# A change to a kernel

A Trainium2 kernel in raw Bass for eight cores. Each change is traced through the code before it is run; then its result is given, and at the end why.

## The inputs

From the reference program:

~~~python
kernel_name = 'mk_adaln_d1_jaxref_2048_691d61'
~~~

The reference program's inputs, by name, type and shape, before any split over the cores:

~~~text
L0_attn_x: float32 [4, 2048, 2048]
L0_attn_Wq: float32 [2048, 2048]
L0_attn_Wk: float32 [2048, 2048]
L0_attn_Wv: float32 [2048, 2048]
L0_attn_Wg: float32 [2048, 48]
L0_attn_Wo: float32 [2048, 2048]
L0_ffn_w_gating: float32 [2, 2048, 8192]
L0_ffn_w_linear: float32 [8192, 2048]
L0_c: float32 [4, 2048]
L0_wmod: float32 [2048, 12288]
~~~

## The kernel

This version passes the check below. Parts that the changes do not touch are left out, as marked.

~~~python
import numpy as np
import ml_dtypes
import concourse.bass as bass
import concourse.mybir as mybir
from concourse.bass_utils import run_bass_kernel_spmd
F32 = mybir.dt.float32
BF16 = mybir.dt.bfloat16
U8 = mybir.dt.uint8
ALU = mybir.AluOpType
AF = mybir.ActivationFunctionType
AX = mybir.AxisListType
BF = ml_dtypes.bfloat16
H, HD, D, NT, OT = 16, 128, 2048, 2048, 1024
NDC = 16
NHC = 64
KAPPA = float(HD) ** -0.5
INVIS = -2097152.0
THR_MIN = -1048576.0
CUR = 4194304.0
KEEP = 2.0 ** 127
EPS = 1e-5
def _cmp_row(b):
    return 32 * (b // 8) + 16 + b % 8
def _blocks(s):
    own = [2 * j + s for j in range(8)]
    oth = [2 * j for j in range(8)] if s == 1 else [15] + [2 * j - 1 for j in range(1, 8)]
    return own, oth
def _perm_ids(s):
    own, oth = _blocks(s)
    return np.concatenate([np.arange(b * 128, b * 128 + 128) for b in own + oth])
def _consts_for_parity(s):
    perm = _perm_ids(s)
# ... lines 33 to 37 left out
    c["cosk"] = np.tile(ck, (2, 1)).astype(BF)
# ... lines 39 to 56 left out
    Z = np.zeros((128, 128), np.float32)
# ... lines 58 to 60 left out
    c["tri"] = (KEEP * (tk <= tq).astype(np.float32)).astype(BF)
    return c
MOD_ORDER = [x for dc in range(16) for x in (16 + dc, dc)] + list(range(32, 96))
def _stage(ins):
    x = np.asarray(ins["L0_attn_x"], dtype=np.float32)
    def f32(n):
        return np.asarray(ins[n], np.float32)
    qkv = np.stack([f32("L0_attn_W" + n).reshape(16, 128, 16, 128) for n in "qkv"])
    wm = f32("L0_wmod").reshape(16, 128, 96, 128)[:, :, MOD_ORDER, :]
# ... lines 70 to 82 left out
    for core in range(8):
# ... lines 84 to 90 left out
        m["cT"] = np.ascontiguousarray(f32("L0_c")[b].reshape(16, 128).T)
        maps.append(m)
    return maps
def _slots():
    out = []
    for g in range(2):
        c0 = 4 * g
        for o in (0, 8):
            out.append((g, [(o + c0, 0, 512, 0)]))
        for o in (0, 8):
            out.append((g, [(o + c0 + 1, 128, 384, 0), (o + c0 + 3, 384, 128, 384)]))
        out.append((g, [(c0 + 2, 256, 256, 0), (8 + c0 + 2, 256, 256, 256)]))
        if g == 1:
            for o in (0, 8):
                for c in range(4):
                    out.append((g, [(o + c, 0, 512, 0)]))
    return out
SLOTS = _slots()
NSL = len(SLOTS)
LAST_OF_G = {max(i for i, s in enumerate(SLOTS) if s[0] == g): g for g in range(2)}
BAND = {5 * g + k: [(jl, a, 8 * a + jl) for jl, a in b]
        for g in range(2) for k, b in enumerate([[(0, 0)], [(0, 1)], [(1, 0), (3, 0)],
                                                 [(1, 1), (3, 1)], [(2, 0), (2, 1)]])}
BSEQ = {p: k for k, p in enumerate(sorted(BAND))}
TRI_SEQ = {p: k for k, p in enumerate(p for p in sorted(BAND) if BAND[p][0][1] == 0)}
PV_AT = {4: [("W", 0), ("W", 1), ("W", 2), ("W", 3)], 5: [("W", 4), ("D", 0), ("D", 1)],
         6: [("D", 2), ("D", 3)], 7: [("D", 4)],
         9: [("W", 5), ("W", 6)], 10: [("W", 7), ("W", 8), ("W", 9)],
         11: [("D", 5), ("D", 6)], 12: [("D", 7), ("D", 8)], 13: [("D", 9), ("D", 10)],
         14: [("D", 11), ("D", 12)], 15: [("D", 13)], 16: [("D", 14)], 17: [("D", 15)],
         18: [("D", 16)], 19: [("D", 17)]}
G_END = {0: 7, 1: 19}
PV_FIRST = {3: [("W", 0), ("W", 1)], 4: [("W", 2), ("W", 3)], 5: [("W", 4)],
            7: [("D", 0), ("D", 1)], 8: [("D", 2), ("D", 3), ("D", 4)],
            10: [("W", 5), ("W", 6)], 11: [("W", 7), ("W", 8), ("W", 9)],
            12: [("D", 5), ("D", 6)], 13: [("D", 7), ("D", 8)], 14: [("D", 9), ("D", 10)],
            15: [("D", 11), ("D", 12)], 16: [("D", 13), ("D", 14)], 17: [("D", 15)],
            18: [("D", 16)], 19: [("D", 17)]}
G_END_FIRST = {0: 8, 1: 19}
MASK_AT = {}
for _p in range(NSL):
    MASK_AT.setdefault((2, 3, 4, 4, 5, 6, 7, 8)[_p] if _p < 8 else _p, []).append(_p)
MASK_FIRST = {5: [0], 6: [1, 2], 7: [3, 4], 8: [5, 6, 7, 8]}
MASK_FIRST.update({p: [p] for p in range(9, NSL)})
NP, NM = 8, 8
N_MM = {"Q": 16, "K": 16, "V": 64}
COST = {"Q": 1.0, "K": 1.0, "V": 0.26}
LATE_V = [("V", H - 1, 1), ("V", H - 1, 3)]
LATE_SLOTS = 5
def _long_tiles(h):
    n = h + 1
    if n == H:
        return LATE_V
    qk = [("Q", n, 0), ("Q", n, 1), ("K", n, 0), ("K", n, 1), ("K", n, 2), ("K", n, 3)]
    if n == H - 1:
        return qk + [("V", n, 0), ("V", n, 2)]
    return qk + [("V", n, 0), ("V", n, 1), ("V", n, 2), ("V", n, 3)]
def _small_at(h):
    n = h + 1
    at = {1 if h < H - 1 else LATE_SLOTS + 1: [("VC", h, 0)], 11: [("OT", h, 0)]}
    if h < 12:
        at[3 if h else 8] = [("MG", h, 0)]
        at[9 if h else 12] = [("MG", h, 1)]
    if h == 0:
        at[3] = [("T", 0, 0), ("T", 0, 1)]
    if h >= 1:
        at[5] = [("OT", h - 1, 1)]
    if n < H:
        at[14] = [("SC", n, 0)]
        at[17] = [("T", n, 0), ("T", n, 1)]
    return at
MG_OF = [("MG", c * 24 // 64 // 2, c * 24 // 64 % 2) for c in range(64)]
MG_BLOCKS = {t: [c for c in range(64) if MG_OF[c] == t] for t in MG_OF}
def _pace(h):
    tiles = _long_tiles(h)
    slow = 2 if h == H - 2 else 1
    costs = [COST[t[0]] * (slow if t[0] == "V" else 1) for t in tiles for _ in range(N_MM[t[0]])]
    ends = [int(x) for x in np.cumsum([N_MM[t[0]] for t in tiles])]
    total = sum(costs)
    nsl = NSL if h < H - 1 else LATE_SLOTS
    counts, done_at, i, acc = [], {}, 0, 0.0
    for p in range(NSL):
        n0 = i
        while i < len(costs) and (acc < total * (p + 1) / nsl - 1e-6 or p >= nsl - 1):
            acc += costs[i]
            i += 1
        counts.append(i - n0)
        done_at[p] = [t for t, en in zip(tiles, ends) if n0 < en <= i]
    return counts, done_at
PACE = [_pace(h) for h in range(H)]
SMALL = [_small_at(h) for h in range(H)]
START_TILES = [("Q", 0, 0), ("Q", 0, 1), ("K", 0, 0), ("K", 0, 1), ("K", 0, 2), ("K", 0, 3),
               ("V", 0, 0), ("V", 0, 1), ("GT", 0, 0), ("V", 0, 2), ("V", 0, 3),
               ("SC", 0, 0)]
PE_ORDER = list(START_TILES)
for _h in range(H):
    for _p in range(NSL):
        PE_ORDER.append(("S", _h, _p))
        PE_ORDER += SMALL[_h].get(_p, [])
        PE_ORDER += PACE[_h][1][_p]
PE_ORDER.append(("OT", H - 1, 1))
F_TILES = [t for t in PE_ORDER if t[0] != "S"]
F_NO = {t: i for i, t in enumerate(F_TILES)}
ACT_KINDS = ("Q", "K", "V", "VC", "OT", "T", "GT", "SC")
DVE_KINDS = ("MG", "SC")
ACT_NO, DVE_NO = {}, {}
for _t in F_TILES:
    if _t[0] in ACT_KINDS:
        ACT_NO[_t] = len(ACT_NO) + 1
    if _t[0] in DVE_KINDS:
        DVE_NO[_t] = len(DVE_NO) + 1
START_BANK = {("K", 0, 0): 0, ("K", 0, 1): 1, ("K", 0, 2): 2, ("K", 0, 3): 3,
              ("Q", 0, 0): 4, ("Q", 0, 1): 5}
F_BANK, F_BEFORE = {}, {}
_kf, _ks, _held = 0, 0, {}
for _t in PE_ORDER:
    if _t in START_BANK:
        F_BANK[_t] = START_BANK[_t]
    elif _t[0] in ("Q", "K", "V"):
        F_BANK[_t] = 6 + _kf % 2
        _kf += 1
    else:
        F_BANK[_t] = 4 + _ks % 2
        _ks += 1
    F_BEFORE[_t] = _held.get(F_BANK[_t])
    _held[F_BANK[_t]] = _t
def _rope_pos(h):
    at = {}
    for p in range(NSL):
        for t in PACE[h][1][p]:
            if t[0] in "QK" and t[2] % 2 == 1:
                at.setdefault(min(p + 2, NSL - 1), []).append(
                    0 if t[0] == "Q" else 1 + t[2] // 2)
    return at
WO_EARLY, WO_FROM = 6, 12
WO_COUNT = [0 if p < WO_FROM else WO_EARLY * 16 * (p - WO_FROM + 1) // (NSL - WO_FROM)
            - WO_EARLY * 16 * (p - WO_FROM) // (NSL - WO_FROM) for p in range(NSL)]
_cum = [sum(WO_COUNT[:p + 1]) for p in range(NSL)]
WO_DONE = {p: [u for u in range(WO_EARLY) if (_cum[p - 1] if p else 0) < 16 * (u + 1) <= _cum[p]]
           for p in range(NSL)}
_ot = F_BANK[("OT", H - 1, 1)]
WO_BANK = [6 + u % 2 if u < 8 else (9 - _ot, _ot, 6, 7)[u % 4] for u in range(32)]
WO_PRIOR = [max([v for v in range(u) if WO_BANK[v] == WO_BANK[u]], default=None) for u in range(32)]
STAT_AT = {}
_v = 0
for _u in range(8, 32):
    STAT_AT[_u] = []
    for _ in range(2):
        if _v <= _u - 2:
            STAT_AT[_u].append(_v)
            _v += 1
STAT_AT[32] = list(range(_v, 32))
UP_ORDER = [(hc, hf) for hf in range(2) for hc in range(4)] + \
           [(hc, hf) for hc in range(4, NHC) for hf in range(2)]
UP_NO = {u: k for k, u in enumerate(UP_ORDER)}
MOD_SLOT = [i % 8 for i in range(32)] + [(0, 1, 8, 9)[i % 4] for i in range(64)]
MOD_AFTER = {3: 0, 6: 1, 9: 2, 12: 3, 15: 4}
MOD_VAL, MOD_PRIOR = [], []
_cnt, _lastin = {}, {}
for _i, _s in enumerate(MOD_SLOT):
    _cnt[_s] = _cnt.get(_s, 0) + 16
    MOD_VAL.append(_cnt[_s])
    MOD_PRIOR.append(_lastin.get(_s))
    _lastin[_s] = _i
def build_nc():
    nc = bass.Bass("TRN2", target_bir_lowering=False)
    def din(name, shape, dt=F32):
        return nc.dram_tensor(name, list(shape), dt, kind="ExternalInput").ap()
    xtok = din("xtok", (NT, D))
    xoT = din("xoT", (128, NDC, OT))
    wqkv = din("wqkv", (H, 128, 3, NDC, 128))
    wo = din("wo", (NDC, 128, NDC, 128))
    wg = din("wg", (128, NDC, 48))
    wu = din("wu", (NHC, 128, 2, NDC, 128))
    wl = din("wl", (NDC, 128, NHC, 128))
    wmod = din("wmod", (96, 128, NDC, 128))
    cT = din("cT", (128, 16))
    cos_c = din("cosk", (128, NT), BF16)
    sin_c = din("sink", (128, NT), BF16)
    ident_c = din("ident", (128, 128), BF16)
    am_c = din("ameans", (128, 256), BF16)
    cmpadd_c = din("cmpadd", (128, 256), BF16)
    curadd_c = din("curadd", (128, 256), BF16)
    swam_c = din("swam", (128, 1024), BF16)
    tri_c = din("tri", (128, 128), BF16)
    outT = nc.dram_tensor("outT", [D, OT], F32, kind="ExternalOutput").ap()
    x2_dr = nc.dram_tensor("x2_dr", [128, NDC, OT], F32, kind="Internal").ap()
    sem = nc.alloc_semaphore
    c0_ld, c1_ld, wg_ld = sem("c0_ld"), sem("c1_ld"), sem("wg_ld")
    x_ld = [sem(f"x_ld{i}") for i in range(4)]
    wm_ld = [sem(f"wm_ld{i}") for i in range(10)]
    w_ld = [[sem(f"w_ld{i}_{k}") for k in range(3)] for i in range(2)]
    sw_ld = [sem(f"sw_ld{i}") for i in range(2)]
    wo_ld = [sem(f"wo_ld{i}") for i in range(NDC)]
    xo_ld = [sem(f"xo_ld{i}") for i in range(NDC)]
    wu_ld = [sem(f"wu_ld{i}") for i in range(4)]
    wl_ld = [sem(f"wl_ld{i}") for i in range(8)]
    x2r_ld = [sem(f"x2r_ld{i}") for i in range(2)]
    out_st = [sem(f"out_st{i}") for i in range(2)]
    x2_st = sem("x2_st")
    silu_e, silu_rdy = sem("silu_e"), sem("silu_rdy")
    dve_ln, st_rdy, act_ln, rs_rdy, nm_rdy = (
        sem("dve_ln"), sem("st_rdy"), sem("act_ln"), sem("rs_rdy"), sem("nm_rdy"))
    xn_rdy, xt_full, xt_evA, xt_evV = sem("xn_rdy"), sem("xt_full"), sem("xt_evA"), sem("xt_evV")
    gm_done, mod_ev, hsc_rdy, gate_e, gate_rdy = (
        sem("gm_done"), sem("mod_ev"), sem("hsc_rdy"), sem("gate_e"), sem("gate_rdy"))
    init_rdy = sem("init_rdy")
    f_full, f_evA, f_evV = sem("f_full"), sem("f_evA"), sem("f_evV")
    s_full, p_rdy, p_used = sem("s_full"), sem("p_rdy"), sem("p_used")
    pw_rdy, pw_used, tri_k = sem("pw_rdy"), sem("pw_used"), sem("tri_k")
    m_rdy, pm_rdy = sem("m_rdy"), sem("pm_rdy")
    o_done, cmp_rdy, cmb, cmb_k = sem("o_done"), sem("cmp_rdy"), sem("cmb"), sem("cmb_k")
    rope_mul, rope_done, kc_rdy = sem("rope_mul"), sem("rope_done"), sem("kc_rdy")
    pc_rdy, rank_k, tin_rdy = sem("pc_rdy"), sem("rank_k"), sem("tin_rdy")
# ... lines 305 to 312 left out
    AMAX = 210688
    arena = nc.alloc_sbuf_tensor("ARENA", [128, AMAX], U8)
    PS = nc.alloc_psum_tensor("PS", [128, 8, 512], F32)
    def V_(off, shape, dt):
        per = int(np.prod(shape[1:])) * mybir.dt.size(dt)
        assert off % 32 == 0 and off + per <= AMAX, (off, per)
        ap = arena[0:shape[0], off:off + per].bitcast(dt)
        if len(shape) > 2:
            names = [f"d{i}" for i in range(1, len(shape))]
            ap = ap.rearrange("p (" + " ".join(names) + ") -> p " + " ".join(names),
                              **{n: shape[i + 1] for i, n in enumerate(names)})
        return ap
    A, B, C, DD = 0, 65536, 131072, 163840
    hT = V_(A, [128, NDC, NT], BF16)
# ... lines 327 to 363 left out
    PW = V_(SC0 + 10496, [128, 4, 2, 128], BF16)
    SM = SC0 + 12800
# ... lines 366 to 378 left out
    XN_OFF = [B + 12288, B + 16384, B + 20480, B + 57472]
    xn = [V_(o, [128, D], BF16) for o in XN_OFF]
    WM_OFF = [DD + 16384 + 4096 * i for i in range(4)] + [B + 45184, B + 28672, B + 49280, B + 53376]
    WM_OFF += [C + 12288, C + 28672]
    wm_sb = [V_(o, [128, NDC, 128], BF16) for o in WM_OFF]
    WO_OFF = [DD + 16384, DD + 20480, A, A + 4096] + [A + 4096 * dc for dc in range(4, NDC)]
# ... lines 385 to 398 left out
    WL_OFF = [DD + 8192 * i for i in range(4)] + [C + 8192 * i for i in range(4)]
    wl_sb = [V_(o, [128, 32, 128], BF16) for o in WL_OFF]
    x2r = V_(SC0, [128, 2, OT], F32)
    def act_at(hc):
        return act_lo[:, hc, :] if hc < 32 else act_hi[:, hc - 32, :]
    def bank(b):
        return PS[:, b, :]
    OALL = PS[:, 0:4, :]
    NF = len(F_TILES)
    def sync_program(e):
        e.dma_start(out=csb, in_=cT).then_inc(c0_ld, 16)
        e.dma_start(out=ident, in_=ident_c).then_inc(c0_ld, 16)
        def load_x(t):
            if t >= 4:
                e.wait_ge(xn_rdy, t - 3)
            e.dma_start(out=x_sb[:, t % 4, :], in_=xtok[t * 128:(t + 1) * 128, :]
                        ).then_inc(x_ld[t % 4], 16)
# ... lines 416 to 421 left out
        def load_xo(dc):
            e.dma_start(out=x2[:, dc, :], in_=xoT[:, dc, :]).then_inc(xo_ld[dc], 16)
        def swap(p):
            h, i = p // 3, p % 3
            second = ("Q", h, 1) if i == 0 else ("K", h, 2 * i - 1)
            e.wait_ge(f_evA, ACT_NO[second])
            if p >= 2:
                e.wait_ge(rope_done, p - 1)
            e.dma_start(out=swp[0:64, p % 2, :], in_=raw[64:128, p % 2, :]
                        ).then_inc(sw_ld[p % 2], 16)
            e.dma_start(out=swp[64:128, p % 2, :], in_=raw[0:64, p % 2, :]
                        ).then_inc(sw_ld[p % 2], 16)
# ... lines 434 to 441 left out
        for dc in range(3, 6):
            load_xo(dc)
        e.wait_ge(s_full, NSL * (H - 1))
        load_xo(6)
        e.wait_ge(s_full, NSL * H)
        load_xo(7)
        load_xo(8)
# ... lines 449 to 459 left out
        def load_x2r(dc):
            if dc >= 2:
                e.wait_ge(out_st[dc % 2], 16 * (dc // 2))
            e.dma_start(out=x2r[:, dc % 2, :], in_=x2_dr[:, dc, :]).then_inc(x2r_ld[dc % 2], 16)
# ... lines 464 to 472 left out
    def gpsimd_program(e):
        def load_mod(c):
            if c >= 36:
                e.wait_ge(f_full, F_NO[MG_OF[c - 36]] + 1)
            elif MOD_PRIOR[c] is not None:
                e.wait_ge(gm_done, MOD_PRIOR[c] + 1)
            e.dma_start(out=wm_sb[MOD_SLOT[c]], in_=wmod[c]).then_inc(wm_ld[MOD_SLOT[c]], 16)
        def load_qkv(h):
            for part in range(3):
                e.dma_start(out=wqkv_sb[:, h % 2, part], in_=wqkv[h, :, part]
                            ).then_inc(w_ld[h % 2][part], 16)
# ... lines 484 to 492 left out
        for h in range(H):
            for c in MG_BLOCKS.get(("MG", h, 0), ()):
                load_mod(32 + c)
            if h + 2 < H:
                e.wait_ge(f_full, F_NO[("V", h, 3)] + 1)
                load_qkv(h + 2)
            for c in MG_BLOCKS.get(("MG", h, 1), ()):
                load_mod(32 + c)
        def load_wo(dc):
            e.dma_start(out=wo_sb[dc], in_=wo[dc]).then_inc(wo_ld[dc], 16)
# ... lines 503 to 508 left out
        def load_up(hc):
            e.dma_start(out=wu_sb[:, hc % 4], in_=wu[hc]).then_inc(wu_ld[hc % 4], 16)
# ... lines 511 to 517 left out
        def load_down(u):
            dc, part = u // 2, u % 2
            e.dma_start(out=wl_sb[u % 8], in_=wl[dc, :, part * 32:(part + 1) * 32, :]
                        ).then_inc(wl_ld[u % 8], 16)
# ... lines 522 to 527 left out
        for u in range(4, 32):
            if u >= 8 and u % 2 == 0:
                e.wait_ge(wl_used, (u - 8) // 2 + 1)
            elif u >= 8:
                e.wait_ge(dn_ps, u - 7)
            load_down(u)
    def tensor_program(e):
        def bank_free(t):
            b = F_BEFORE[t]
            if b is not None and b[0] == "S":
                e.wait_ge(p_rdy, b[1] * NSL + b[2] + 1)
            if b in ACT_NO:
                e.wait_ge(f_evA, ACT_NO[b])
            if b in DVE_NO:
                e.wait_ge(f_evV, DVE_NO[b])
        def proj_tile(t):
            kind, n, i = t
            bank_free(t)
            part = 0 if kind == "Q" else 1
            e.wait_ge(w_ld[n % 2][part], 16 * (n // 2 + 1))
            for dc in range(NDC):
                mm = e.matmul(bank(F_BANK[t]), wqkv_sb[:, n % 2, part, dc, :],
                              hT[:, dc, i * 512:(i + 1) * 512],
                              start=(dc == 0), stop=(dc == NDC - 1))
                if dc == NDC - 1:
                    mm.then_inc(f_full, 1)
                yield mm
        def v_tile(t):
# ... lines 556 to 558 left out
            for k in range(4):
                c = 4 * i + k
                for dc in range(NDC):
                    mm = e.matmul(bank(F_BANK[t])[:, k * 128:(k + 1) * 128],
                                  hT[:, dc, c * 128:(c + 1) * 128],
                                  wqkv_sb[:, n % 2, 2, dc, :],
                                  start=(dc == 0), stop=(dc == NDC - 1))
                    if k == 3 and dc == NDC - 1:
                        mm.then_inc(f_full, 1)
                    yield mm
        def vc_tile(t):
            h = t[1]
            bank_free(t)
            e.wait_ge(f_evA, ACT_NO[("V", h, 3)])
            for c in range(16):
                mm = e.matmul(bank(F_BANK[t])[:, 0:128], am[:, 118 - _cmp_row(2 * c):246 - _cmp_row(2 * c)],
                              V_sb[:, h % 2, c, 0:128], start=(c == 0), stop=(c == 15))
                if c == 15:
                    mm.then_inc(f_full, 1)
                yield mm
        def ot_tile(t):
            _, h, g = t
            bank_free(t)
            for jl in range(4):
                e.wait_ge(cmb, 8 * h + 4 * g + jl + 1)
                mm = e.matmul(bank(F_BANK[t])[:, jl * 128:(jl + 1) * 128],
                              o_sb[:, g, jl, :], ident, start=True, stop=True)
                if jl == 3:
                    mm.then_inc(f_full, 1)
                yield mm
        def sc_tile(t):
            n = t[1]
            bank_free(t)
            e.wait_ge(kc_rdy, 2 * n + 2)
            for j in range(8):
                yield e.matmul(bank(F_BANK[t])[:, j * 32:(j + 1) * 32],
                               Q_sb[:, n % 2, j * 128:(j + 1) * 128], kcmp[:, n % 2, :],
                               start=(j == 0), stop=False)
            yield e.matmul(bank(F_BANK[t])[:, 0:256], ident, cmpadd,
                           start=False, stop=True).then_inc(f_full, 1)
        def t_tile(t):
            _, n, i = t
            bank_free(t)
            e.wait_ge(tin_rdy, 3 * n + 3)
            for k in range(4):
                mm = e.matmul(bank(F_BANK[t])[:, k * 128:(k + 1) * 128],
                              Tin[:, 4 * i + k, :], ident, start=True, stop=True)
                if k == 3:
                    mm.then_inc(f_full, 1)
                yield mm
        def mg_tile(t):
            bank_free(t)
            blocks = MG_BLOCKS[t]
            for k, c in enumerate(blocks):
                e.wait_ge(wm_ld[MOD_SLOT[32 + c]], MOD_VAL[32 + c])
                for dc in range(NDC):
                    mm = e.matmul(bank(F_BANK[t])[:, k:k + 1], wm_sb[MOD_SLOT[32 + c]][:, dc, :],
                                  silu[:, dc:dc + 1], start=(dc == 0), stop=(dc == NDC - 1))
                    if k == len(blocks) - 1 and dc == NDC - 1:
                        mm.then_inc(f_full, 1)
                    yield mm
        def wo_tile(u):
# ... lines 621 to 628 left out
            elif u == 8:
                e.wait_ge(p_rdy, NSL * H)
            else:
                e.wait_ge(f_evA, ACT_NO[("OT", H - 1, 1)])
# ... lines 633 to 640 left out
        TILE = {"Q": proj_tile, "K": proj_tile, "V": v_tile, "VC": vc_tile, "OT": ot_tile,
                "SC": sc_tile, "T": t_tile, "MG": mg_tile}
        def xt_tile(t):
            e.wait_ge(xn_rdy, t + 1)
            for i in range(4):
                b = 4 * t + i
                if b >= 6 and b % 2 == 0:
                    e.wait_ge(xt_evA, (b - 6) // 2 + 1)
                elif b >= 6:
# ... lines 650 to 656 left out
        def gemv(dc):
            if dc >= 2:
                e.wait_ge(mod_ev, 2 * (dc - 1))
            for a in range(2):
                c = 2 * dc + a
                e.wait_ge(wm_ld[MOD_SLOT[c]], MOD_VAL[c])
                for kc in range(NDC):
                    mm = e.matmul(bank(6 + dc % 2)[:, a:a + 1], wm_sb[MOD_SLOT[c]][:, kc, :],
                                  silu[:, kc:kc + 1], start=(kc == 0), stop=(kc == NDC - 1))
                mm.then_inc(gm_done, 1)
# ... lines 667 to 690 left out
        for t in START_TILES[6:]:
            if t[0] == "GT":
                bank_free(t)
                e.wait_ge(wg_ld, 16)
                for j in range(8):
                    for dc in range(NDC):
                        mm = e.matmul(bank(F_BANK[t])[:, j * 48:(j + 1) * 48],
                                      hT[:, dc, j * 128:(j + 1) * 128], wg_sb[:, dc, :],
                                      start=(dc == 0), stop=(dc == NDC - 1))
                mm.then_inc(f_full, 1)
            elif t[0] == "V":
                for _ in v_tile(t):
                    pass
            elif t[0] == "SC":
                e.wait_ge(c1_ld, 16 * 7)
                for _ in sc_tile(t):
                    pass
        def scores(h, p):
            g, segs = SLOTS[p]
            if p == 0:
                e.wait_ge(rope_done, 3 * h + 3)
            bank_free(("S", h, p))
            sb = bank(F_BANK[("S", h, p)])
            for n, (c, q0, wd, c0) in enumerate(segs):
                qs = slice(g * 512 + q0, g * 512 + q0 + wd)
                mm = e.matmul(sb[:, c0:c0 + wd], K_sb[:, h % 2, c * 128:(c + 1) * 128],
                              Q_sb[:, h % 2, qs], start=(n == 0), stop=(n == len(segs) - 1))
            mm.then_inc(s_full, 1)
        def pv_band(h, p):
            g = SLOTS[p][0]
            grp = 2 * h + g
            e.wait_ge(pw_rdy, 10 * h + BSEQ[p] + 1)
            if p == 0:
                e.wait_ge(f_evA, ACT_NO[("V", h, 3 if h < H - 1 else 2)])
                if h == 0:
                    e.wait_ge(init_rdy, 9)
            elif g == 1 and h == H - 1:
                e.wait_ge(f_evA, ACT_NO[("V", h, 3)])
            for jl, a, c in BAND[p]:
                if a == 0 and grp >= 1:
                    e.wait_ge(cmb, 4 * (grp - 1) + jl + 1)
                mm = e.matmul(bank(jl)[:, 129:258], PW[:, jl, a, :],
                              V_sb[:, h % 2, c + 4 * g, 0:129], start=(a == 0), stop=False)
            mm.then_inc(pw_used, 1)
        def pv(h, p):
            g, segs = SLOTS[p]
            gs = h * NSL + p
            e.wait_ge(pm_rdy, gs + 1)
            P = P_sb[gs % NP]
            for (c, q0, wd, c0) in segs:
                for k in range(wd // 128):
                    jl = q0 // 128 + k
                    mm = e.matmul(bank(jl)[:, 0:129], P[:, c0 + k * 128:c0 + (k + 1) * 128],
                                  V_sb[:, h % 2, c, 0:129], start=False, stop=False)
            mm.then_inc(p_used, 1)
            if p in LAST_OF_G:
                e.wait_ge(f_evA, ACT_NO[("VC", h, 0)])
                for jl in range(4):
                    e.matmul(bank(jl)[:, 258:386],
                             T_sb[:, h % 2, g * 512 + jl * 128:g * 512 + (jl + 1) * 128],
                             vcmp[:, h % 2, :], start=False, stop=True).then_inc(o_done, 1)
        def values(h, p):
            for kind, q in (PV_AT if h else PV_FIRST).get(p, ()):
                if kind == "W":
                    pv_band(h, q)
                else:
                    pv(h, q)
        def fillers(h):
            for t in _long_tiles(h):
                for mm in TILE[t[0]](t):
                    yield mm
            if h == H - 1:
                for u in range(WO_EARLY):
                    for mm in wo_tile(u):
                        yield mm
        for h in range(H):
            stream = fillers(h)
            for p in range(NSL):
                scores(h, p)
                if h >= 1:
                    values(h - 1, NSL + p)
                values(h, p)
                for t in SMALL[h].get(p, ()):
                    for _ in TILE[t[0]](t):
                        pass
                for _ in range(PACE[h][0][p] + (WO_COUNT[p] if h == H - 1 else 0)):
                    next(stream)
            for _ in stream:
                pass
        for p in range(NSL, NSL + 2):
            values(H - 1, p)
        for u in range(WO_EARLY, 8):
            for _ in wo_tile(u):
                pass
        for _ in ot_tile(("OT", H - 1, 1)):
            pass
        def stats(u):
            hf, dc = u // 16, u % 16
            e.wait_ge(x2b_rdy, u + 1)
            e.matmul(bank(hf), ones, x2b[:, u % 2, :], start=(dc == 0), stop=(dc == 15))
            e.wait_ge(sq_rdy, u + 1)
            e.matmul(bank(2 + hf), ones, sqr[:, u % 2, :], start=(dc == 0), stop=(dc == 15)
                     ).then_inc(sq_free, 1)
        for u in range(8, 32):
            for _ in wo_tile(u):
                pass
            for v in STAT_AT[u]:
                stats(v)
        for v in STAT_AT[32]:
            stats(v)
        for k, (hc, hf) in enumerate(UP_ORDER):
            e.wait_ge(wu_ld[hc % 4], 16 * (hc // 4 + 1))
            if k == 0:
                e.wait_ge(x2_rdy, 32)
                e.wait_ge(h2_rdy, 16)
            if k == 2:
                e.wait_ge(var_rdy, 2)
            if k == 4:
                e.wait_ge(h2_rdy, 32)
            if k >= 4:
                e.wait_ge(act_rdy, k - 3)
            for proj in range(2):
                for dc in range(NDC):
                    mm = e.matmul(bank(2 * ((k + 2) % 4) + proj), wu_sb[:, hc % 4, proj, dc, :],
                                  h2[:, hf, dc, :], start=(dc == 0), stop=(dc == NDC - 1))
            mm.then_inc(up_ps, 1)
        for u in range(32):
            dc, part = u // 2, u % 2
            e.wait_ge(wl_ld[u % 8], 16 * (u // 8 + 1))
            if u == 0:
                e.wait_ge(act_rdy, 125)
            if u == 1:
                e.wait_ge(act_rdy, 128)
            for hf in range(2):
                if part == 0 and dc >= 4:
                    e.wait_ge(res_rdy, 2 * (dc - 4) + hf + 1)
                for hl in range(32):
                    mm = e.matmul(bank((2 * dc + hf + 4) % 8), wl_sb[u % 8][:, hl, :],
                                  act_at(part * 32 + hl)[:, hf * 512:(hf + 1) * 512],
                                  start=(part == 0 and hl == 0), stop=(part == 1 and hl == 31))
                if part == 1:
                    mm.then_inc(dn_ps, 1)
                elif hf == 1:
                    mm.then_inc(wl_used, 1)
    def scalar_program(e):
        e.wait_ge(c0_ld, 32)
        e.activation(silu1, csb, AF.Exp, scale=-1.0).then_inc(silu_e, 1)
        def xt_out(t):
            for i in (0, 2):
                b = 4 * t + i
                e.wait_ge(xt_full, b + 1)
                e.activation(hT[:, 4 * i:4 * i + 4, t * 128:(t + 1) * 128],
                             bank(b % 6).rearrange("p (c n) -> p c n", c=4), AF.Copy
                             ).then_inc(xt_evA, 1)
        e.wait_ge(init_rdy, 9)
        for t in range(NDC):
            e.wait_ge(st_rdy, t + 1)
            e.activation(rstd1[:, t:t + 1], mv[:, t, 1:2], AF.Ln, bias=epsv).then_inc(act_ln, 1)
            e.wait_ge(act_ln, t + 1)
            e.activation(rstd1[:, t:t + 1], rstd1[:, t:t + 1], AF.Exp, scale=-0.5
                         ).then_inc(rs_rdy, 1)
            e.wait_ge(nm_rdy, t + 1)
            if t >= 4:
                e.wait_ge(xt_full, 4 * (t - 3))
            e.activation(xn[t % 4], x_sb[:, t % 4, :], AF.Identity, bias=nmr[:, t:t + 1],
                         scale=rstd1[:, t:t + 1]).then_inc(xn_rdy, 1)
            if t >= 1:
                xt_out(t - 1)
        xt_out(15)
        def drain(t):
            kind, n, i = t
            src = bank(F_BANK[t])
            e.wait_ge(f_full, F_NO[t] + 1)
            if kind == "VC":
                e.activation(vcmp[:, n % 2, :], src[:, 0:128], AF.Copy).then_inc(f_evA, 1)
            elif kind == "V":
                e.activation(V_sb[:, n % 2, 4 * i:4 * i + 4, 0:128],
                             src.rearrange("p (c d) -> p c d", c=4), AF.Copy).then_inc(f_evA, 1)
            elif kind in "QK":
                p = 3 * n + (0 if kind == "Q" else 1 + i // 2)
                if p >= 2:
                    e.wait_ge(rope_done, p - 1)
                e.activation(raw[:, p % 2, (i % 2) * 512:(i % 2 + 1) * 512], src, AF.Copy
                             ).then_inc(f_evA, 1)
            elif kind == "OT":
                e.activation(oT[:, i, n, :], src, AF.Copy).then_inc(f_evA, 1)
            elif kind == "SC":
                if n >= 1:
                    e.wait_ge(tin_rdy, 3 * n)
                e.activation(pc.rearrange("p a b -> p (a b)"), src[:, 0:256], AF.Exp,
                             scale=KAPPA / 64.0).then_inc(f_evA, 1)
            elif kind == "T":
                e.activation(T_sb[:, n % 2, i * 512:(i + 1) * 512], src, AF.Identity, scale=tsc
                             ).then_inc(f_evA, 1)
            elif kind == "GT":
                e.activation(gates.rearrange("p a b -> p (a b)"), src[:, 0:384], AF.Exp,
                             scale=-1.0).then_inc(f_evA, 1)
        def cmp_out(h, g):
            grp = 2 * h + g
            e.wait_ge(o_done, 4 * grp + 4)
            if grp >= 1:
                e.wait_ge(cmb, 4 * grp)
            e.activation(t_sb, OALL[:, :, 258:386], AF.Copy).then_inc(cmp_rdy, 1)
        for t in START_TILES:
            if t[0] in ACT_KINDS:
                drain(t)
        for h in range(H):
            for p in range(NSL):
                gs = h * NSL + p
                e.wait_ge(s_full, gs + 1)
                if gs >= NP:
                    e.wait_ge(p_used, gs - NP + 1)
                e.activation(P_sb[gs % NP], bank(F_BANK[("S", h, p)]), AF.Exp, scale=KAPPA
                             ).then_inc(p_rdy, 1)
                if p == G_END[1] - NSL and h >= 1:
                    cmp_out(h - 1, 1)
                if p == (G_END if h else G_END_FIRST)[0]:
                    cmp_out(h, 0)
                for t in SMALL[h].get(p, []) + PACE[h][1][p]:
                    if t[0] in ACT_KINDS:
                        drain(t)
        cmp_out(H - 1, 1)
        drain(("OT", H - 1, 1))
        def apply2(k):
            hf, dc = k // 16, k % 16
            e.wait_ge(t2_rdy, k + 1)
            e.activation(h2[:, hf, dc, :], t2[:, k % 2, :], AF.Identity,
                         bias=modv[:, 48 + dc:49 + dc], scale=onepc[:, 16 + dc:17 + dc]
                         ).then_inc(h2_rdy, 1)
        def rstd2(hf):
            e.wait_ge(var_rdy, hf + 1)
            e.activation(varr, varr, AF.Ln, bias=epsv).then_inc(ln2_a, 1)
            e.wait_ge(ln2_a, hf + 1)
            e.activation(rstdr, varr, AF.Exp, scale=-0.5).then_inc(rstd_rdy, 1)
        e.wait_ge(mod2_rdy, 3)
        e.wait_ge(cmb, 8 * H)
        for u in range(32):
            hf, dc = u // 16, u % 16
            e.wait_ge(x2_rdy, u + 1)
            if u >= 2:
                e.wait_ge(sq_free, u - 1)
            e.activation(x2b[:, u % 2, :], x2[:, dc, hf * 512:(hf + 1) * 512], AF.Copy
                         ).then_inc(x2b_rdy, 1)
            e.activation(sqr[:, u % 2, :], x2[:, dc, hf * 512:(hf + 1) * 512], AF.Square
                         ).then_inc(sq_rdy, 1)
            if u == 18:
                rstd2(0)
            if 19 <= u < 27:
                apply2(2 * (u - 19))
                apply2(2 * (u - 19) + 1)
        rstd2(1)
        for k in range(16, 32):
            apply2(k)
        for k in range(128):
            e.wait_ge(up_ps, k + 1)
            if k >= 2:
                e.wait_ge(act_rdy, k - 1)
            e.activation(gel[:, k % 2, :], bank(2 * ((k + 2) % 4)), AF.Gelu_apprx_tanh
                         ).then_inc(gel_rdy, 1)
    def vector_program(e):
        e.memset(epsv, EPS).then_inc(init_rdy, 1)
        e.memset(ones, 1.0).then_inc(init_rdy, 1)
        e.memset(V_sb[:, :, :, 128:130], 1.0).then_inc(init_rdy, 1)
        e.memset(Tin, 0.0).then_inc(init_rdy, 1)
        e.memset(tsc, 1.0).then_inc(init_rdy, 1)
        e.wait_ge(init_rdy, 5)
        for q in range(4):
            e.memset(tsc[32 * q:32 * q + 16], KEEP).then_inc(init_rdy, 1)
        lnk = 0
        e.wait_ge(silu_e, 1)
        e.tensor_scalar(silu1, silu1, 1.0, None, ALU.add).then_inc(dve_ln, 1)
        e.wait_ge(dve_ln, 1)
        e.reciprocal(silu1, silu1).then_inc(dve_ln, 1)
        e.wait_ge(dve_ln, 2)
        e.tensor_tensor(silu, silu1, csb, ALU.mult).then_inc(silu_rdy, 1)
        lnk = 2
        def stats1(t):
            nonlocal lnk
            e.wait_ge(x_ld[t % 4], 16 * (t // 4 + 1))
            for q in range(4):
                e.bn_stats(out=bnst[:, t % 4, q, :], in_=x_sb[:, t % 4, q * 512:(q + 1) * 512]
                           ).then_inc(dve_ln, 1)
                lnk += 1
            e.wait_ge(dve_ln, lnk)
            e.bn_aggr(out=mv[:, t, :], in_=bnst[:, t % 4]).then_inc(st_rdy, 1)
        def xt_out(t):
            for i in (1, 3):
                b = 4 * t + i
                e.wait_ge(xt_full, b + 1)
                e.tensor_copy(hT[:, 4 * i:4 * i + 4, t * 128:(t + 1) * 128],
                              bank(b % 6).rearrange("p (c n) -> p c n", c=4)
                              ).then_inc(xt_evV, 1)
        def mod_evac(dc):
            e.wait_ge(gm_done, 2 * dc + 2)
            e.tensor_scalar(onepc[:, dc:dc + 1], bank(6 + dc % 2)[:, 0:1], 1.0, None, ALU.add
                            ).then_inc(mod_ev, 1)
            e.tensor_copy(modv[:, dc:dc + 1], bank(6 + dc % 2)[:, 1:2]).then_inc(mod_ev, 1)
        stats1(0)
        for t in range(NDC):
# ... lines 990 to 1061 left out
        def drain(t):
            kind, n, i = t
            e.wait_ge(f_full, F_NO[t] + 1)
            if kind == "MG":
                blocks = MG_BLOCKS[t]
                e.tensor_copy(modv[:, 32 + blocks[0]:33 + blocks[-1]],
                              bank(F_BANK[t])[:, 0:len(blocks)]).then_inc(f_evV, 1)
            elif kind == "SC":
                top8(t)
        ck = 0
        def combine(h, g):
            nonlocal ck
            e.wait_ge(cmp_rdy, 2 * h + g + 1)
            e.reciprocal(rden, OALL[:, :, 128:258:129]).then_inc(cmb_k, 1)
            e.wait_ge(cmb_k, ck + 1)
            e.tensor_tensor(cof, rden, gates[:, 4 * g:4 * g + 4, 16 + h:33 + h:16], ALU.mult
                            ).then_inc(cmb_k, 1)
            e.wait_ge(cmb_k, ck + 2)
            if h >= 1:
                e.wait_ge(f_full, F_NO[("OT", h - 1, g)] + 1)
            for jl in range(4):
                e.scalar_tensor_tensor(t_sb[:, jl, :], bank(jl)[:, 0:128], cof[:, jl, 0:1],
                                       t_sb[:, jl, :], ALU.mult, ALU.add).then_inc(cmb_k, 1)
            for jl in range(4):
                e.wait_ge(cmb_k, ck + 3 + jl)
                e.scalar_tensor_tensor(o_sb[:, g, jl, :], bank(jl)[:, 129:257], cof[:, jl, 1:2],
                                       t_sb[:, jl, :], ALU.mult, ALU.add).then_inc(cmb, 1)
            ck += 6
# ... lines 1090 to 1114 left out
        def heads(P, p):
            k = p % 5
            if k < 2:
                return P[:, 0:128]
            return P.rearrange("p (s n) -> p s n", n=128)[:, 0:(3 if k == 4 else 4):(2 if k == 4 else 3), :]
        def twice(tab):
            return tab.unsqueeze(1).broadcast_to([128, 2, 128])
        def band(h, p):
            k, gs = p % 5, h * NSL + p
            P = P_sb[gs % NP]
            e.wait_ge(p_rdy, gs + 1)
            nb = 10 * h + BSEQ[p]
            if nb >= 5:
                e.wait_ge(pw_used, nb - 4)
            own, oth = swam[:, 1, 0:128], swam[:, 1, 128:256]
            if k == 0:
                e.tensor_tensor(PW[:, 0, 0, :], heads(P, p), own, ALU.min).then_inc(pw_rdy, 1)
                e.tensor_tensor(heads(P, p), heads(P, p), tri, ALU.min).then_inc(tri_k, 1)
            elif k == 1:
                e.tensor_tensor(PW[:, 0, 1, :], heads(P, p), swam[:, 0, 128:256] if p == 1 else oth,
                                ALU.min).then_inc(pw_rdy, 1)
            elif k == 2:
                e.tensor_tensor(PW[:, 1:4:2, 0, :], heads(P, p), twice(own), ALU.min
                                ).then_inc(pw_rdy, 1)
                e.tensor_tensor(heads(P, p), heads(P, p), twice(tri), ALU.min).then_inc(tri_k, 1)
            elif k == 3:
                e.tensor_tensor(PW[:, 1:4:2, 1, :], heads(P, p), twice(oth), ALU.min
                                ).then_inc(pw_rdy, 1)
            else:
                e.tensor_tensor(PW[:, 2, :, :], heads(P, p),
                                swam[:, 1, 0:256].rearrange("p (s n) -> p s n", s=2), ALU.min
                                ).then_inc(pw_rdy, 1)
                e.wait_ge(pw_rdy, nb + 1)
                e.tensor_tensor(P[:, 0:128], P[:, 0:128], tri, ALU.min).then_inc(tri_k, 1)
        m_count = 0
        m_of = {}
        def spread(h, p):
            nonlocal m_count
            g, segs = SLOTS[p]
            gs = h * NSL + p
            e.wait_ge(f_evA, ACT_NO[("T", h, g)])
            if gs >= NM:
                e.wait_ge(pm_rdy, gs - NM + 1)
            for (c, q0, wd, c0) in segs:
                q = g * 512 + q0
                e.stream_shuffle(M_32[:, gs % NM, c0 // 2:(c0 + wd) // 2],
                                 T_32[:, h % 2, q // 2:(q + wd) // 2], [c] * 32
                                 ).then_inc(m_rdy, 1)
                m_count += 1
            m_of[gs] = m_count
        def select(h, p):
            gs = h * NSL + p
            P = P_sb[gs % NP]
            e.wait_ge(m_rdy, m_of[gs])
            if p in TRI_SEQ:
                e.wait_ge(tri_k, 6 * h + TRI_SEQ[p] + 1)
            elif p in BAND:
                e.wait_ge(pw_rdy, 10 * h + BSEQ[p] + 1)
            else:
                e.wait_ge(p_rdy, gs + 1)
            e.tensor_tensor(P, P, M_sb[:, gs % NM, :], ALU.min).then_inc(pm_rdy, 1)
        def residual(u):
            hf, dc = u // 16, u % 16
            if hf == 0:
                e.wait_ge(xo_ld[dc], 16)
            e.wait_ge(wo_ps, u + 1)
            x2u = x2[:, dc, hf * 512:(hf + 1) * 512]
            e.scalar_tensor_tensor(x2u, bank(WO_BANK[u]), modv[:, 32 + dc:33 + dc], x2u,
                                   ALU.mult, ALU.add).then_inc(x2_rdy, 1)
        for h in range(H):
            ropes = _rope_pos(h)
            if h == H - 1:
                e.wait_ge(f_evV, DVE_NO[MG_OF[63]])
                clamp(32)
                clamp(80)
                e.tensor_scalar(onepc[:, 16:32], modv[:, 64:80], 1.0, None, ALU.add
                                ).then_inc(mod2_rdy, 1)
                e.wait_ge(mod2_rdy, 3)
            for p in range(NSL):
                gs = h * NSL + p
                if p in BAND:
                    band(h, p)
                at = MASK_AT if h else MASK_FIRST
                for q in at.get(p, ()):
                    select(h, q)
                for q in at.get(p + 1, ()):
                    spread(h, q)
                if p == G_END[1] - NSL and h >= 1:
                    combine(h - 1, 1)
                if p == (G_END if h else G_END_FIRST)[0]:
                    combine(h, 0)
                for t in SMALL[h].get(p, []) + PACE[h][1][p]:
                    if t[0] in DVE_KINDS:
                        drain(t)
                for i in ropes.get(p, ()):
                    rope(h + 1, i)
                if h == H - 1:
                    for u in WO_DONE[p]:
                        residual(u)
        combine(H - 1, 1)
        vk = 0
        def norm2(hf):
            nonlocal vk
            e.wait_ge(sq_free, 16 * hf + 16)
            if hf == 1:
                e.wait_ge(t2_rdy, 16)
            e.tensor_scalar(mrr, bank(hf), 1.0 / D, None, ALU.mult).then_inc(var_k, 1)
            e.wait_ge(var_k, vk + 1)
            e.tensor_tensor(rstdr, mrr, mrr, ALU.mult).then_inc(var_k, 1)
            e.wait_ge(var_k, vk + 2)
            vk += 2
            e.scalar_tensor_tensor(varr, bank(2 + hf), 1.0 / D, rstdr, ALU.mult, ALU.subtract
                                   ).then_inc(var_rdy, 1)
        def norm2b(hf):
            e.wait_ge(rstd_rdy, hf + 1)
            e.tensor_tensor(mrr, mrr, rstdr, ALU.mult).then_inc(mr_rdy, 1)
            e.wait_ge(mr_rdy, hf + 1)
        def apply2(k):
            hf, dc = k // 16, k % 16
            if k >= 2:
                e.wait_ge(h2_rdy, k - 1)
            e.tensor_tensor(t2[:, k % 2, :], x2[:, dc, hf * 512:(hf + 1) * 512], rstdr, ALU.mult
                            ).then_inc(t1_k, 1)
            e.wait_ge(t1_k, k + 1)
            e.tensor_tensor(t2[:, k % 2, :], t2[:, k % 2, :], mrr, ALU.subtract
                            ).then_inc(t2_rdy, 1)
        for u in range(WO_EARLY, 32):
            residual(u)
            if u == 17:
                e.wait_ge(x2_rdy, 16)
                norm2(0)
            if u == 18:
                norm2b(0)
            if 19 <= u < 27:
                apply2(2 * (u - 19))
                apply2(2 * (u - 19) + 1)
        e.wait_ge(x2_rdy, 32)
        norm2(1)
        norm2b(1)
        for k in range(16, 32):
            apply2(k)
        for k, (hc, hf) in enumerate(UP_ORDER):
            if hc == 32 and hf == 0:
                e.wait_ge(x2_st, 32 * 16)
            e.wait_ge(gel_rdy, k + 1)
            e.tensor_tensor(act_at(hc)[:, hf * 512:(hf + 1) * 512], gel[:, k % 2, :],
                            bank(2 * ((k + 2) % 4) + 1), ALU.mult).then_inc(act_rdy, 1)
        for dc in range(NDC):
            e.wait_ge(x2r_ld[dc % 2], 16 * (dc // 2 + 1))
            for hf in range(2):
                e.wait_ge(dn_ps, 2 * dc + hf + 1)
                e.scalar_tensor_tensor(x2r[:, dc % 2, hf * 512:(hf + 1) * 512],
                                       bank((2 * dc + hf + 4) % 8), modv[:, 80 + dc:81 + dc],
                                       x2r[:, dc % 2, hf * 512:(hf + 1) * 512],
                                       ALU.mult, ALU.add).then_inc(res_rdy, 1)
    with nc.Block() as blk:
        @blk.sync
        def _(eng):
            sync_program(eng)
        @blk.gpsimd
        def _(eng):
            gpsimd_program(eng)
        @blk.tensor
        def _(eng):
            tensor_program(eng)
        @blk.vector
        def _(eng):
            vector_program(eng)
        @blk.scalar
        def _(eng):
            scalar_program(eng)
    return nc
def kernel(**inputs):
    maps = _stage(inputs)
    nc = build_nc()
    res = run_bass_kernel_spmd(nc, maps, core_ids=list(range(8)))
    out = np.zeros((4, NT, D), np.float32)
    for core in range(8):
        b, s = core // 2, core % 2
        own = _perm_ids(s)[0:OT]
        oTv = np.asarray(res.results[core]["outT"])
        out[b, own] = oTv.T
    return out
~~~

## The check

Each version is built for the chip and then run in the instruction-level simulator with its race detector on. The run must end, and the outputs must be finite and agree with the reference within bounds. A version can fail by a data race, a semaphore race, a deadlock, NaN or inf, wrong values, a read of memory that it has not written, or a refusal by the build. The simulator fills memory that was never written with NaN and refuses most reads of bytes that still belong to an earlier tile.

## Change 1, to the kernel above

~~~diff
--- before.py
+++ after.py
@@ -179,6 +179,10 @@
     return counts, done_at
 PACE = [_pace(h) for h in range(H)]
 SMALL = [_small_at(h) for h in range(H)]
+def _tiles_at(h, p):
+    small = SMALL[h].get(p, [])
+    return ([t for t in small if t[0] == "T"] + PACE[h][1][p] +
+            [t for t in small if t[0] != "T"])
 START_TILES = [("Q", 0, 0), ("Q", 0, 1), ("K", 0, 0), ("K", 0, 1), ("K", 0, 2), ("K", 0, 3),
                ("V", 0, 0), ("V", 0, 1), ("GT", 0, 0), ("V", 0, 2), ("V", 0, 3),
                ("SC", 0, 0)]
@@ -186,8 +190,7 @@
 for _h in range(H):
     for _p in range(NSL):
         PE_ORDER.append(("S", _h, _p))
-        PE_ORDER += SMALL[_h].get(_p, [])
-        PE_ORDER += PACE[_h][1][_p]
+        PE_ORDER += _tiles_at(_h, _p)
 PE_ORDER.append(("OT", H - 1, 1))
 F_TILES = [t for t in PE_ORDER if t[0] != "S"]
 F_NO = {t: i for i, t in enumerate(F_TILES)}
@@ -215,13 +218,7 @@
     F_BEFORE[_t] = _held.get(F_BANK[_t])
     _held[F_BANK[_t]] = _t
 def _rope_pos(h):
-    at = {}
-    for p in range(NSL):
-        for t in PACE[h][1][p]:
-            if t[0] in "QK" and t[2] % 2 == 1:
-                at.setdefault(min(p + 2, NSL - 1), []).append(
-                    0 if t[0] == "Q" else 1 + t[2] // 2)
-    return at
+    return {7: [0], 10: [1], 13: [2]} if h < H - 1 else {}
 WO_EARLY, WO_FROM = 6, 12
 WO_COUNT = [0 if p < WO_FROM else WO_EARLY * 16 * (p - WO_FROM + 1) // (NSL - WO_FROM)
             - WO_EARLY * 16 * (p - WO_FROM) // (NSL - WO_FROM) for p in range(NSL)]
@@ -770,11 +767,17 @@
                 if h >= 1:
                     values(h - 1, NSL + p)
                 values(h, p)
-                for t in SMALL[h].get(p, ()):
-                    for _ in TILE[t[0]](t):
-                        pass
+                small = SMALL[h].get(p, ())
+                for t in small:
+                    if t[0] == "T":
+                        for _ in t_tile(t):
+                            pass
                 for _ in range(PACE[h][0][p] + (WO_COUNT[p] if h == H - 1 else 0)):
                     next(stream)
+                for t in small:
+                    if t[0] != "T":
+                        for _ in TILE[t[0]](t):
+                            pass
             for _ in stream:
                 pass
         for p in range(NSL, NSL + 2):
@@ -906,7 +909,7 @@
                     cmp_out(h - 1, 1)
                 if p == (G_END if h else G_END_FIRST)[0]:
                     cmp_out(h, 0)
-                for t in SMALL[h].get(p, []) + PACE[h][1][p]:
+                for t in _tiles_at(h, p):
                     if t[0] in ACT_KINDS:
                         drain(t)
         cmp_out(H - 1, 1)
@@ -1203,7 +1206,7 @@
                     combine(h - 1, 1)
                 if p == (G_END if h else G_END_FIRST)[0]:
                     combine(h, 0)
-                for t in SMALL[h].get(p, []) + PACE[h][1][p]:
+                for t in _tiles_at(h, p):
                     if t[0] in DVE_KINDS:
                         drain(t)
                 for i in ropes.get(p, ()):
~~~

### Trace

1. The hunks, in order.
   - `_tiles_at(h, p)` is new: T tiles of the slot, then the Q/K/V tiles finishing there, then the other small tiles.
   - `PE_ORDER` uses it, so `F_NO`, `ACT_NO`, `DVE_NO`, `F_BANK` and `F_BEFORE` are recomputed.
   - `_rope_pos` becomes fixed: 7, 10, 13 for h < 15, empty for h = 15. It touches `rope_done`, `kc_rdy`, `raw` and `swp`.
   - The tensor loop issues T tiles, then the stream, then the other small tiles. PSUM banks 4 to 7 and `f_full` are touched.
   - The scalar and vector loops drain by `_tiles_at`; `f_evA` and `f_evV` are touched.

2. Base counts. `SLOTS` has 5 entries for g = 0 and 13 for g = 1, so NSL = 18. For h < 14 the costs are 96 + 256 × 0.26 = 162.56, or 9.031 per slot. For h = 14 there are two V tiles at double cost, giving the same total. Matmul counts reach 19 after p = 1, 28 after p = 2, 37 after p = 3, 64 after p = 6, 73 after p = 7, 82 after p = 8, 91 after p = 9 and 100 after p = 10. Hence Q0 ends at p = 1, Q1 at p = 3, K1 at p = 6, K2 at p = 8 and K3 at p = 10.

3. Does the tensor queue's real completion order match `F_NO`? At p = 1 the stream finishes Q0 and issues three matmuls of Q1, then VC runs whole. `_tiles_at` gives Q0, VC. At p = 17 the queue runs T, T and then the stream's last V; `_tiles_at` gives T, T, V. At p = 14 it runs the stream and then SC, as listed. For h = 15 the WO matmuls start at p = 12, while small tiles sit at 5, 6 and 11, so none mix. The increment numbers agree, since matmuls start and complete in program order.

4. Do the banks move? Q/K/V tiles after the start use `6 + _kf % 2`, and their relative order is unchanged. S and small tiles use `4 + _ks % 2`; no slot mixes T with another small kind (h = 0 has T alone at 3; T(n) is alone at 17), so that order is unchanged too. VC interrupts an open Q1 group at p = 1, but Q1 is in bank 6 or 7 and VC in 4 or 5. The Trainium skill limits what a `first_mm` clears to its own 2 KiB bank, so Q1's partial sum survives.

5. Can a stream tile now wait on a drain sitting behind a later small tile? Q1 starts in p = 1 and waits through `bank_free` on the occupant two tiles back, V(h,3) for the usual head, drained at p = 17 of the previous head. K3 starts at p = 8 and needs K1, drained at p = 6. V0 starts at p = 10 and needs K2, drained at p = 8. Every such drain precedes the current slot's small tiles in `_tiles_at`. No reversed wait appears.

6. Small tiles against scores. Take MG at p = 3 for h ≥ 1: its bank holds S(2), already covered by `p_rdy`; S(5) later waits for `f_evV` from the vector drain at p = 3. That vector slot needs only `p_rdy` for slots up to 3 and the T drain. For h = 0, MG at p = 8 is drained after `combine(0, 0)`, which needs `cmp_rdy` from scalar p = 8, which needs `o_done` from tensor p = 8 values. `values` is issued before the MG tile and needs `pm_rdy` of slot 4, selected at vector p = 7. This ends.

7. Does postponing rope 0 to p = 7 form a cycle? The K drain has `e.wait_ge(rope_done, p - 1)` with p = 3n + 1 + i // 2. K(n,2) has p = 3n + 2 and needs rope_done 3n + 1, which is rope(n,0). Scalar reaches that drain at p = 8. Vector at p = 7 runs band(7), select(6), spread(7) and spread(8), `combine(h, 0)`, then the rope. The combine needs `cmp_rdy` from scalar p = 7, ahead of the stalled drain. The swap needs Q1, drained at scalar p = 3. So vector p = 7 needs nothing at or behind scalar p = 8's drain.

8. The same place for h = 0. Vector p = 7 does select(3) and select(4), then spreads 5 to 8. Spread waits T(0,1), drained at scalar p = 3, and spread(8) needs pm_rdy 1. Band(7) has nb = 7 and needs pw_used 3; bands W0 to W2 run on the tensor queue by p = 4. `combine(0, 0)` is at p = 8, after the rope. Scalar p = 8 runs `cmp_out(0, 0)` before K2's drain; it depends on select(4) at vector p = 7, ahead of the rope there. The chain closes.

9. Do rope 1 at p = 10 and rope 2 at p = 13 come in time? Rope 1 needs K1 (scalar p = 6). Rope 2 needs K3 (scalar p = 10) and a swap after rope_done 3n + 1. The consumer is `e.wait_ge(kc_rdy, 2 * n + 2)` in SC at tensor p = 14. Vector p = 13 needs exponentials for slots up to 13 and T, all ahead of SC; S(13) is already issued. The next Q drain needs rope_done 3n + 2, met before the next head. `scores` at p = 0 needs 3h + 3, also met. The body of `rope` is left out; its order 0, 1, 2 and count of three per head are kept.

10. Is any memory overwritten because ropes are later? K2's write of `raw` in rope 0's buffer is held by that rope_done wait. `swap(p)` likewise waits for rope_done p - 1 before refilling `swp[p % 2]`. Rope's targets for head h + 1 share parity with h - 1, whose reads were further in the past under the new timing.

11. GpSimd waits. `load_mod` for block c waits `f_full` at the tile holding a block four earlier, always an earlier MG tile, since tiles hold two or three blocks. `load_qkv` waits V(h,3), which stays last at p = 17 of the preceding head, so all Q/K/V reads of that parity are done. Both use `F_NO` by name.

12. Remaining waits by name. `combine` waits F_NO of OT(h-1, g) before rewriting `o_sb`; OT(h-1,1) at p = 5 needs combine at p = 1, and OT(h,0) at p = 11 needs combine at p = 7 or 8. For h = 15, VC at p = 6 follows V(15,3), drained at p = 4; the old `_rope_pos` was empty there as well. `MOD_AFTER` and `WO_DONE` depend on neither order.

13. Weighing. The riskiest change is rope 0 moving to vector p = 7 with the K2 drain at scalar p = 8 depending on it; `e.wait_ge(rope_done, p - 1)` protects the buffer, and the rope sits one slot ahead of that drain, so no cycle forms. The bodies of `rope`, `top8`, `wo_tile` and part of `sync_program` are unseen. The printed lines show consistent reordering on all three engines, so a pass is expected.

Verdict before the run: it passes the check (chance of passing: 90 in 100).

### Result

The version passed the check. It also gave the right result on a Trainium2 chip.

## Why change 1 passed

A near version deadlocked:

~~~text
DeadlockException: Deadlock detected!
simulate(): machine quiescent with 5 timeline(s) still parked — deadlock:
  Core 0: DVE is stuck at I-23939 (EventSemaphore, just before kernel.py:1018): sw_ld0 (Sem123) is 768 and must be >= 800. Everything found on this core that adds to it has run; SP I-272 (DMACopy, kernel.py:429) is the last in program order.
  Core 0: SP is stuck at I-283 (EventSemaphore, just before kernel.py:420): s_full (Sem194) is 281 and must be >= 288. PE I-12681 (Matmult, kernel.py:713) would add 1, but comes 10 instructions after I-12671, where PE is stuck; 6 more instructions would add to it.
[cut]
~~~

From that version to this one:

~~~diff
--- before.py
+++ after.py
@@ -219,5 +219,5 @@
     _held[F_BANK[_t]] = _t
 def _rope_pos(h):
-    return {7: [0], 10: [1], 13: [2]}
+    return {7: [0], 10: [1], 13: [2]} if h < H - 1 else {}
 WO_EARLY, WO_FROM = 6, 12
 WO_COUNT = [0 if p < WO_FROM else WO_EARLY * 16 * (p - WO_FROM + 1) // (NSL - WO_FROM)
~~~

The easiest place to break was the fixed rope table at the last head. The vector loop calls `rope(h + 1, i)` for every entry of `_rope_pos(h)`, so at h = 15 an entry would ask for head 16, which has no Q or K tiles. The old function found none there, because `_long_tiles(15)` is `LATE_V`, V tiles only. In this version `if h < H - 1 else {}` takes over that protection.

The near version lacks only that guard. `swap(p)` adds 32 to `sw_ld[p % 2]` in two DMAs, with p running over three ropes per head: p = 0 to 47 gives 24 even values, so `sw_ld0` ends at 24 × 32 = 768. A rope for p = 48 would wait for 25 × 32 = 800. That is DVE's wait in the message, which says that everything adding to the semaphore has run. The body of `rope` is left out, so naming `rope(16, 0)` at p = 7 is likely, not read. The rule, a wait above all increments never ends, comes from the code and the message.

The other risk, a cycle through K2's drain waiting on rope 0, does not arise: for h ≥ 1, `combine(h, 0)` at p = 7 needs nothing of the scalar queue past slot 7, ahead of that drain, and at h = 0 the combine comes at p = 8, after the rope.

The trace in hindsight. The forecast was right. Step 7 settled the new position of rope 0. Step 12 touched the last head with "the old `_rope_pos` was empty there as well" but did not ask what the fixed table without its guard would do; the near run answers that.

False in step 2: "100 after p = 10". The target is 162.56 × 11/18 = 99.34; 96 Q/K matmuls cost 96 and V costs 0.26, so 13 more are issued: 109. K3 still ends at p = 10.

False in step 6: "needs only `p_rdy` for slots up to 3 and the T drain". At h ≥ 1 band 3 also waits `pw_used` for 10h − 1, met in the previous head.

Steps 9 and 10 rested partly on the unseen `rope`; the pass settles that doubt.

To carry over. When a schedule derived from the tiles actually present is replaced by a fixed table, run the first and last trip and check that each entry names work that exists, comparing its waits with the total its producers ever add.
